# Overlapping the attention mixer's last turns with the start of the FFN: new SBUF and PSUM placement for mixer tensors, and the hand-over on all queues

A Trainium2 kernel in raw Bass, reviewed for correctness before it was run.

## The reference

~~~python
import numpy as np
import jax
import jax.numpy as jnp
def _softmax(x, axis=-1):
    return jax.nn.softmax(x, axis=axis)
def _gelu(x):
    return jax.nn.gelu(x, approximate=True)
def _silu(x):
    return jax.nn.silu(x)
def _sigmoid(x):
    return jax.nn.sigmoid(x)
def _layernorm(x, axis=-1, eps=1e-05):
    m = jnp.mean(x, axis=axis, keepdims=True)
    v = jnp.var(x, axis=axis, keepdims=True)
    return (x - m) / jnp.sqrt(v + eps)
def _scatter_add(tgt, idx, src, axis=0):
    return tgt.at[idx].add(src)
def _segment_sum(src, seg, n):
    return jax.ops.segment_sum(src, seg, n)
kernel_name = 'mk_xattn_ffn_d1_seqx_r4_9cdcb7'
def setup_inputs(seed: int=0):
    np.random.seed(seed)
    _w = jnp.asarray
    def _rec_inputs():
        import jax
        import jax.numpy as jnp
        _rk = jax.random.key(seed)
        x = -0.0003929 + 0.9999 * jax.random.normal(jax.random.fold_in(_rk, 1), (16, 128, 1024), jnp.float32)
        _lenS = 128 - jax.random.randint(jax.random.fold_in(_rk, 7), (16,), 0, max(1, 128 // 4) + 1, jnp.int32)
        _lenS2 = 128 - jax.random.randint(jax.random.fold_in(_rk, 8), (16,), 0, max(1, 128 // 4) + 1, jnp.int32)
        _ctx_4096P = jax.random.normal(jax.random.fold_in(_rk, 11), (16, 16, 1024), jnp.float32)
        _ctx_4096c = jax.random.dirichlet(jax.random.fold_in(_rk, 511), 0.3 * jnp.ones((16,), jnp.float32), (16, 128))
        _ctx_4096t = jnp.einsum('bsk,bkd->bsd', _ctx_4096c, _ctx_4096P)
        _ctx_4096t = _ctx_4096t * jax.lax.rsqrt(jnp.mean(jnp.square(_ctx_4096t)) + 1e-12) * 0.953939
        ctx_4096 = 2.81802e-05 + 1.00001 * (_ctx_4096t + 0.3 * jax.random.normal(jax.random.fold_in(_rk, 611), (16, 128, 1024), jnp.float32))
        return (x, ctx_4096)
    x, ctx_4096 = _rec_inputs()
    def _L0_xattn_setup():
        import jax, jax.numpy as jnp
        import numpy as np
        EMB_DIM = 128
        HEADS = 8
        key = jax.random.key(seed)
        kq, kk, kv = jax.random.split(key, 3)
        B, C, N = (8, EMB_DIM, 1024)
        q = jax.random.normal(kq, (B, C, N), dtype=jnp.float32)
        k = jax.random.normal(kk, (B, C, N), dtype=jnp.float32)
        v = jax.random.normal(kv, (B, C, N), dtype=jnp.float32)
        return {'q': q, 'k': k, 'v': v}
    _L0_xattn_all = _L0_xattn_setup()
    _L0_xattn_in = {k: v for k, v in _L0_xattn_all.items() if k in ()}
    del _L0_xattn_all
    def _L0_ffn_setup():
        import jax, jax.numpy as jnp
        import numpy as np
        NF4 = jnp.array([-1.0, -0.6961928009986877, -0.5250730514526367, -0.39491748809814453, -0.28444138169288635, -0.18477343022823334, -0.09105003625154495, 0.0, 0.07958029955625534, 0.16093020141124725, 0.24611230194568634, 0.33791524171829224, 0.44070982933044434, 0.5626170039176941, 0.7229568362236023, 1.0], dtype=jnp.float32)
        BLOCK = 64
        def dequant_nf4(codes, scales):
            out_dim, in_dim = codes.shape
            vals = NF4[codes].reshape(out_dim, in_dim // BLOCK, BLOCK)
            return (vals * scales[:, :, None]).reshape(out_dim, in_dim)
        key = jax.random.key(seed)
        ks = jax.random.split(key, 7)
        H, I = (1024, 2752)
        B, S = (4, 512)
        return {'x': jax.random.normal(ks[0], (B, S, H), dtype=jnp.float32), 'gate_codes': jax.random.randint(ks[1], (I, H), 0, 16, dtype=jnp.int32), 'gate_scales': jax.random.uniform(ks[2], (I, H // BLOCK), dtype=jnp.float32) * 0.02, 'up_codes': jax.random.randint(ks[3], (I, H), 0, 16, dtype=jnp.int32), 'up_scales': jax.random.uniform(ks[4], (I, H // BLOCK), dtype=jnp.float32) * 0.02, 'down_codes': jax.random.randint(ks[5], (H, I), 0, 16, dtype=jnp.int32), 'down_scales': jax.random.uniform(ks[6], (H, I // BLOCK), dtype=jnp.float32) * 0.02}
    _L0_ffn_all = _L0_ffn_setup()
    _L0_ffn_in = {k: v for k, v in _L0_ffn_all.items() if k in ('gate_codes', 'gate_scales', 'up_codes', 'up_scales', 'down_codes', 'down_scales')}
    del _L0_ffn_all
    return {'x': x, 'ctx_4096': ctx_4096, 'L0_ffn_gate_codes': _L0_ffn_in['gate_codes'], 'L0_ffn_gate_scales': _L0_ffn_in['gate_scales'], 'L0_ffn_up_codes': _L0_ffn_in['up_codes'], 'L0_ffn_up_scales': _L0_ffn_in['up_scales'], 'L0_ffn_down_codes': _L0_ffn_in['down_codes'], 'L0_ffn_down_scales': _L0_ffn_in['down_scales']}
def reference(x, ctx_4096, L0_ffn_gate_codes, L0_ffn_gate_scales, L0_ffn_up_codes, L0_ffn_up_scales, L0_ffn_down_codes, L0_ffn_down_scales):
    import jax
    import jax.numpy as jnp
    def _L0_xattn_ref(q, k, v):
        import jax, jax.numpy as jnp
        import numpy as np
        EMB_DIM = 128
        HEADS = 8
        B, C, N = q.shape
        H = HEADS
        dh = C // H
        qh = q.transpose(0, 2, 1).reshape(B, N, H, dh)
        kh = k.transpose(0, 2, 1).reshape(B, N, H, dh)
        vh = v.transpose(0, 2, 1).reshape(B, N, H, dh)
        qh = jax.nn.softmax(qh, axis=3)
        kh = jax.nn.softmax(kh, axis=1)
        kvs = jnp.einsum('bnhd,bnhe->bhde', kh, vh)
        out = jnp.einsum('bnhd,bhde->bnhe', qh, kvs)
        return out.transpose(0, 2, 3, 1).reshape(B, C, N)
    def _L0_ffn_ref(x, gate_codes, gate_scales, up_codes, up_scales, down_codes, down_scales):
        import jax, jax.numpy as jnp
        import numpy as np
        NF4 = jnp.array([-1.0, -0.6961928009986877, -0.5250730514526367, -0.39491748809814453, -0.28444138169288635, -0.18477343022823334, -0.09105003625154495, 0.0, 0.07958029955625534, 0.16093020141124725, 0.24611230194568634, 0.33791524171829224, 0.44070982933044434, 0.5626170039176941, 0.7229568362236023, 1.0], dtype=jnp.float32)
        BLOCK = 64
        def dequant_nf4(codes, scales):
            out_dim, in_dim = codes.shape
            vals = NF4[codes].reshape(out_dim, in_dim // BLOCK, BLOCK)
            return (vals * scales[:, :, None]).reshape(out_dim, in_dim)
        Wg = dequant_nf4(gate_codes, gate_scales)
        Wu = dequant_nf4(up_codes, up_scales)
        Wd = dequant_nf4(down_codes, down_scales)
        gate = jnp.einsum('bsh,ih->bsi', x, Wg)
        up = jnp.einsum('bsh,ih->bsi', x, Wu)
        inter = jax.nn.silu(gate) * up
        return jnp.einsum('bsi,hi->bsh', inter, Wd)
    x = x + _L0_xattn_ref(_layernorm(x, axis=-1), ctx_4096, ctx_4096)
    x = x + _L0_ffn_ref(_layernorm(x, axis=-1), L0_ffn_gate_codes, L0_ffn_gate_scales, L0_ffn_up_codes, L0_ffn_up_scales, L0_ffn_down_codes, L0_ffn_down_scales)
    return x
_drawn_inputs = setup_inputs
def setup_inputs(seed=0):
    import zlib
    import numpy as np
    out = dict(_drawn_inputs(seed))
    spreads = {}
    factors = {'L0_ffn_gate_scales': 8.0, 'L0_ffn_up_scales': 8.0, 'L0_ffn_down_scales': 8.0}
    for name, (base, spread) in spreads.items():
        noise = np.random.default_rng([zlib.crc32(name.encode()), seed]).standard_normal(out[name].shape)
        drawn = base * np.exp(spread * noise) if base else spread * noise
        out[name] = jnp.asarray(drawn.astype(out[name].dtype))
    for name, factor in factors.items():
        out[name] = (out[name] * factor).astype(out[name].dtype)
    return out
~~~

## The kernel before

This version passed the check below.

Parts that the change does not touch are left out, as marked.

~~~python
from contextlib import ExitStack
import concourse.bass as bass
from concourse import mybir
F32 = mybir.dt.float32
F32R = mybir.dt.float32r
I32 = mybir.dt.int32
BF16 = mybir.dt.bfloat16
ALU = mybir.AluOpType
ACT = mybir.ActivationFunctionType
AX = mybir.AxisListType
P = 128
HEADS = 8
BLOCK = 64
EPS = 1e-5
WIDE = 512
XS = 4
LR = 4
LINES = [(0.30380716919898987, 1.1266502141952515), (0.1301555633544922, 0.12570476531982422),
         (0.09966795146465302, 0.014562471769750118), (0.09105003625154495, 0.0),
         (0.08134990185499191, -0.0017696022987365723), (0.09180294722318649, -0.02929653413593769),
         (0.12190717458724976, -0.16882604360580444), (0.2770431637763977, -1.2163453102111816)]
CENTRE = 7.0
# ... lines 23 to 27 left out
class Steps:
    def __init__(self, sem):
        self.sem, self.base, self.local = sem, 0, 0
    def mark(self, ins):
        ins.then_inc(self.sem, 1)
        self.local += 1
        return self.base + self.local
    def enter(self, p, per, first=0):
        start = self.base + self.local - first * per
        self.base, self.local, self.start, self.per = p * per + start, 0, start, per
    def leave(self, end):
        assert self.local == self.per, (self.local, self.per)
        self.base, self.local = self.start + end * self.per, 0
# ... lines 41 to 43 left out
def xattn_ffn(nc, x, ctx, gu_codes, gu_scales, d_codes, d_scales, out):
    B, C, N = x.shape
    T = B * C
    GU = gu_codes.shape[0]
    KT = d_codes.shape[0]
    HT = N // P
    TB = T // WIDE
    TT = T // P
    HALF = P // 2
    QT = WIDE // P
    FULL = KT - 1
    ITEM = HT * P
    assert C == P and ITEM == N and GU == 2 * FULL + 1 and N == 2 * WIDE and T == TB * WIDE
    assert QT == XS and B % XS == 0 and B >= 2 * XS and FULL % 2 == 1 and TB == 4
    NI = GU + KT
    x1_dram = nc.dram_tensor("x1_scratch", (B, P, N), F32).ap()
    wd_dram = nc.dram_tensor("wd_scratch", (KT, P, N), F32).ap()
    inter_dram = nc.dram_tensor("inter_scratch", (TT, P, KT, P), F32).ap()
    with ExitStack() as st:
        def sb(name, shape, dt):
            return st.enter_context(nc.sbuf_tensor(name, shape, dt))
        def sem(name):
            return st.enter_context(nc.semaphore(name))
        R1 = sb("R1", [P, 2 * HT * T], F32R)
        R2 = sb("R2", [P, 8 * ITEM], F32R)
        F = sb("F", [P, 15 * N], F32)
        ident = sb("ident", [P, P], F32)
        headmask = sb("headmask", [P, P], F32)
        headsel = sb("headsel", [P, HEADS], F32)
        halfneg = sb("halfneg", [P, 1], F32)
        one = sb("one", [P, 1], F32)
# ... lines 75 to 81 left out
        rstd2 = sb("rstd2", [P, 1], F32)
        nmr = sb("nmr", [P, 1], F32)
        nmr2 = sb("nmr2", [P, 1], F32)
        nkmax = sb("nkmax", [P, 1], F32)
        ksum = sb("ksum", [P, 1], F32)
        rksum = [sb(f"rksum{s}", [P, 1], F32) for s in range(2)]
        rden = sb("rden", [P, HT * HEADS], F32)
        kvs = sb("kvs", [P, P], F32)
        banks = [st.enter_context(nc.psum_tensor(f"bank{i}", [P, 2, WIDE], F32)) for i in range(4)]
        xh, xl = [R1[:, :].rearrange("p (b q t n) -> p b q t n", b=TB, q=2, t=HT)[:, :, q] for q in range(2)]
        wgu = R2[:, :].rearrange("p (s q g n) -> p s q g n", s=2, q=2, g=2)
        def f(i, n=1):
            return F[:, i * N:(i + n) * N]
        codes = [f(0).bitcast(I32), f(1).bitcast(I32)]
        scales = [f(2), f(3)]
        code7 = [f(4).bitcast(BF16)[:, s * N:(s + 1) * N] for s in range(2)]
        lines = [f(5 + i) for i in range(LR)]
        low, high = f(9), f(10)
        w = [f(11), f(12)]
        silu = [F[:, 13 * N + s * WIDE:13 * N + (s + 1) * WIDE] for s in range(2)]
        inter = [F[:, 14 * N + s * WIDE:14 * N + (s + 1) * WIDE] for s in range(2)]
        xs, cs = [f(13), f(10), f(0), f(12)], [f(14), f(1)]
        x1 = [f(2), f(3)]
        expq = [f(4), f(11)]
        expk, expkT, ctxT, x2, rdenw = [f(5 + i) for i in range(5)]
        pAttn, pX2T, pCtxT = [banks[i][:, :, :].rearrange("p a n -> p (a n)") for i in range(3)]
        pRdenT, pExpkT = pAttn, pCtxT
        pDen = banks[3][:, 0, 0:HT * HEADS]
        pKV = banks[3][:, 1, 0:P]
        HW = KT * WIDE
        IT = KT * P
        wdh, wdl = [R1[:, 0:2 * HW].rearrange("p (k q n) -> p k q n", k=KT, q=2)[:, :, q] for q in range(2)]
        WB = 2 * HT * WIDE // (2 * WIDE)
        ih = [R2[:, 0:IT], R1[:, 2 * HW:2 * HW + IT]]
        il = [R1[:, 2 * HW + IT:2 * HW + 2 * IT], R1[:, 2 * HW + 2 * IT:2 * HW + 3 * IT]]
        FS = 15
        rest = [IT, IT + WIDE, 5 * ITEM, 5 * ITEM + WIDE, 7 * ITEM, 7 * ITEM + WIDE, 4 * ITEM]
        stage = [F[:, k * WIDE:(k + 1) * WIDE] for k in range(FS)] + \
                [R2[:, a:a + WIDE].bitcast(F32) for a in rest]
        it = [F[:, FS * WIDE + s * IT:FS * WIDE + (s + 1) * IT] for s in range(2)]
        free = FS * WIDE + 2 * IT
        xo = [F[:, free + s * WIDE:free + (s + 1) * WIDE] for s in range(2)]
        yo = [F[:, free + (2 + s) * WIDE:free + (3 + s) * WIDE] for s in range(2)]
        assert 2 * HW + 3 * IT <= 2 * HT * T and IT + 2 * WIDE <= 4 * ITEM and FS + len(rest) == KT
        assert free >= 13 * N and free + 4 * WIDE <= 15 * N and IT <= 4 * ITEM
        GROUPS = [(0, 4), (4, 8), (8, 12), (12, FS), (FS, FS + 2), (FS + 2, FS + 4), (FS + 4, FS + 6), (FS + 6, KT)]
        consts_ready = sem("consts_ready")
        x_in = [sem(f"x_in{s}") for s in range(XS)]
        ctx_in = [sem(f"ctx_in{s}") for s in range(2)]
        x1_free = [sem(f"x1_free{s}") for s in range(2)]
        veps_ready, rstd_ready, nmr_ready = sem("veps_ready"), sem("rstd_ready"), sem("nmr_ready")
        veps2_ready, rstd2_ready, nmr2_ready = sem("veps2_ready"), sem("rstd2_ready"), sem("nmr2_ready")
        kmax_ready, expq_ready, expk_ready = sem("kmax_ready"), sem("expq_ready"), sem("expk_ready")
        ctx_turned, ctxT_ready = sem("ctx_turned"), sem("ctxT_ready")
        expk_turned, expkT_ready = sem("expk_turned"), sem("expkT_ready")
        den_done, rden_ready, rdenw_ready = sem("den_done"), sem("rden_ready"), sem("rdenw_ready")
        rksum_ready, rden_turned = sem("rksum_ready"), sem("rden_turned")
        kv_done, kvs_ready, softq_ready = sem("kv_done"), sem("kvs_ready"), sem("softq_ready")
        attn_done, x1_ready, x2_ready = sem("attn_done"), sem("x1_ready"), sem("x2_ready")
        x2_turned, xh_ready, xl_ready = sem("x2_turned"), sem("xh_ready"), sem("xl_ready")
        codes_in = [sem(f"codes_in{s}") for s in range(2)]
        scales_in = [sem(f"scales_in{s}") for s in range(2)]
        code7_ready, line_ready, lines_merged = sem("code7_ready"), sem("line_ready"), sem("lines_merged")
        w_ready, wh_ready, wl_ready = sem("w_ready"), sem("wh_ready"), sem("wl_ready")
        wd_stored = [sem(f"wd_stored{s}") for s in range(2)]
        gate_done, up_done, silu_ready = sem("gate_done"), sem("up_done"), sem("silu_ready")
        blocks_done = sem("blocks_done")
        up_copied = sem("up_copied")
        inter_stored = [sem(f"inter_stored{s}") for s in range(2)]
# ... lines 151 to 161 left out
        NCONST = 3
        LOOPS = B // XS - 1
        PAIRS = FULL // 2
        TILES = 2 * TT
        def batch(p, k, d):
            if isinstance(p, int) and not 0 <= p * XS + k - d < B:
                return None
            return Batch(p, k - d)
        def mixer(engine, turn, stages, before=None, after=None, first=0):
            for k in range(first, XS):
                turn(0, k)
# ... lines 173 to 181 left out
        def tokens_of(v, b):
            cols = slice(b.xslot * P, (b.xslot + 1) * P)
            if isinstance(b.n, int):
                return v[:, b.xround, :, cols]
            return v[:, bass.ds(b.xround, 1), :, cols].rearrange("p o t n -> p (o t) n")
        block = st.enter_context(nc.Block())
        @block.sync
        def _(sp):
            def load_codes(n, slot, src):
                sp.dma_start(codes[slot], src).then_inc(codes_in[slot], 16)
            def load_scales(n, slot, src):
                sp.dma_start(scales[slot], src.unsqueeze(1).to_broadcast([2, BLOCK, ITEM])).then_inc(scales_in[slot], 16)
            def at(a, i):
                return a[i] if isinstance(i, int) else a[bass.ds(i, 1)].rearrange("o p n -> (o p) n")
            def load_item(n, slot, cod, scl, i):
                wait(sp, code7_ready, n - 1)
                load_codes(n, slot, at(cod, i))
                wait(sp, w_ready, n - 1)
                load_scales(n, slot, at(scl, i))
            def load_x(b):
                sp.dma_start(xs[b.xslot], at(x, b.n)).then_inc(x_in[b.xslot], 16)
            def load_ctx(b):
                sp.dma_start(cs[b.slot], at(ctx, b.n)).then_inc(ctx_in[b.slot], 16)
            load_item(0, 0, gu_codes, gu_scales, 0)
            load_item(1, 1, gu_codes, gu_scales, 1)
            def mixer_turn(p, k):
                b, old = batch(p, k, 0), batch(p, k, XS)
                if old:
                    sp.wait_ge(x1_ready, old.n + 1)
                if b and batch(p, k, 2):
                    load_x(b)
                    sp.wait_ge(ctx_turned, b.n - 1)
                    sp.wait_ge(expk_ready, b.n - 1)
                    load_ctx(b)
                if old:
                    sp.dma_start(at(x1_dram, old.n), x1[old.slot]).then_inc(x1_free[old.slot], 16)
            load_x(Batch(0, 0))
            load_ctx(Batch(0, 0))
            sp.wait_ge(code7_ready, 2)
            load_ctx(Batch(0, 1))
            sp.wait_ge(w_ready, 2)
            load_x(Batch(0, 1))
            sp.wait_ge(wl_ready, 2)
            mixer(sp, mixer_turn, XS + 1)
            sp.wait_ge(xl_ready, B)
            for s in range(2):
                sp.wait_ge(x1_free[s], 16 + B // 2 * 16)
            load_item(2, 0, d_codes, d_scales, 0)
            load_item(3, 1, gu_codes, gu_scales, 2)
            def store_block(c, tb, rows=None):
                s = tb % 2
                sp.wait_ge(blocks_done, c * TB + tb + 1 + TB)
                if rows is None:
                    dst = inter_dram[tb * QT:(tb + 1) * QT, :, bass.ds(c, 1), :].rearrange("q p o n -> p (q o) n")
                    sp.dma_start(dst, inter[s].rearrange("p (q n) -> p q n", q=QT)).then_inc(inter_stored[s], 16)
                    return
                for a in range(2):
                    dst = inter_dram[tb * QT:(tb + 1) * QT, a * HALF:(a + 1) * HALF, c, :].rearrange("q p n -> p q n")
                    sp.dma_start(dst, inter[s][0:HALF, :].rearrange("p (q n) -> p q n", q=QT)).then_inc(inter_stored[s], 16)
            def store_wd(c, par):
                sp.wait_ge(w_ready, c * 3 + 3)
                sp.dma_start(at(wd_dram, c), w[par]).then_inc(wd_stored[par], 16)
            with sp.Fori(0, PAIRS) as p:
                for j in range(2):
                    c = p * 2 + j
                    n = p * 6 + 2 + 3 * j
                    load_item(n + 2, j, gu_codes, gu_scales, c * 2 + 3)
                    store_wd(c, j)
                    store_block(c, 0)
                    load_item(n + 3, 1 - j, d_codes, d_scales, c + 1)
                    store_block(c, 1)
                    load_item(n + 4, j, gu_codes, gu_scales, c * 2 + 4)
                    store_block(c, 2)
                    store_block(c, 3)
# ... lines 256 to 264 left out
            def load_tile(t, slot, half, cols=(0, KT)):
# ... lines 266 to 268 left out
                dst = it[slot][:, a * P:b * P].rearrange("p (k n) -> p k n", n=P)
                src = inter_dram[t] if isinstance(t, int) else \
                    inter_dram[bass.ds(t, 1)].rearrange("o p k n -> (o p) k n")
                sp.dma_start(dst, src[:, a:b, :]).then_inc(inter_in[slot], 16)
# ... lines 273 to 277 left out
            sp.wait_ge(code7_ready, NI)
            sp.wait_ge(wd_stored[0], 16 * (FULL // 2 + 1))
            sp.wait_ge(wd_stored[1], 16 * (FULL // 2))
            load_stage(0, 0)
            sp.wait_ge(w_ready, NI)
# ... lines 283 to 285 left out
            load_stage(0, 2)
            sp.wait_ge(wd_stored[0], 16 * (FULL // 2 + 2))
            for s in range(2):
                sp.wait_ge(inter_stored[s], 16 * 2 * FS)
# ... lines 290 to 294 left out
            store_block(FULL, 1, HALF)
            sp.wait_ge(up_done, FULL * TB)
            load_stage(0, 4)
            load_stage(0, 5)
            store_block(FULL, 2, HALF)
            load_stage(0, 6)
            store_block(FULL, 3, HALF)
            sp.wait_ge(gate_done, TB * KT)
            load_stage(0, 7)
            for s in range(2):
                sp.wait_ge(inter_stored[s], 16 * (2 * FULL + 4))
            for t in range(2):
                sp.dma_start(it[t][:, FS * P:].rearrange("p (k n) -> p k n", n=P),
# ... lines 308 to 336 left out
        def _(pool):
# ... lines 338 to 343 left out
            D = P // HEADS
            for a, cols in ((headmask[:, :].rearrange("p (h d) -> p h d", h=HEADS), D), (headsel[:, :].unsqueeze(2), 1)):
# ... lines 346 to 348 left out
                nc.gpsimd.affine_select(out=a, in_=a, compare_op=ALU.is_ge, fill=0.0, base=D - 1,
                                        pattern=[[D, HEADS], [0, cols]], channel_multiplier=-1).then_inc(consts_ready, 1)
            def power(src_ready, n, dst, src, ready):
                pool.wait_ge(src_ready, n + 1)
                nc.gpsimd.tensor_tensor(dst, src, halfneg[:, :], ALU.pow).then_inc(ready, 1)
            def mixer_turn(p, k):
                a, b, c = batch(p, k, 0), batch(p, k, 3), batch(p, k, 1)
                if a:
                    wait(pool, expq_ready, a.n)
                    power(veps_ready, a.n, rstd[:, :], veps[:, :], rstd_ready)
                if b:
                    wait(pool, x2_ready, b.n)
                    power(veps2_ready, b.n, rstd2[:, :], veps2[:, :], rstd2_ready)
                if c:
                    pool.wait_ge(rden_ready, c.n + 1)
                    wait(pool, rden_turned, c.n)
                    nc.gpsimd.tensor_tensor(rdenw.rearrange("p (t d) -> p t d", d=D),
                                            rden[:, :].unsqueeze(2).to_broadcast([P, HT * HEADS, D]),
                                            one[:, :].unsqueeze(2).to_broadcast([P, HT * HEADS, D]),
                                            ALU.mult).then_inc(rdenw_ready, 1)
            mixer(pool, mixer_turn, 4)
        def lines_of(act, n, s, middle=None):
            act.wait_ge(code7_ready, n + 1)
            for q in range(8):
# ... lines 373 to 377 left out
                nc.scalar.activation(lines[q % LR], code7[s], ACT.Copy, bias=offset, scale=slope).then_inc(line_ready, 1)
                if q == LR - 1 and middle:
                    middle()
        @block.scalar
        def _(act):
            def hi_of(n, s, c, g, par):
                act.wait_ge(w_ready, n + 1)
                wait(act, up_done, (c - 1) * TB)
                nc.scalar.activation(wgu[:, par, 0, g], w[s], ACT.Copy).then_inc(wh_ready, 1)
            def mixer_turn(p, k):
                a, b, c = batch(p, k, 0), batch(p, k, 3), batch(p, k, 2)
                if a:
                    act.wait_ge(nmr_ready, a.n + 1)
                    wait(act, attn_done, a.n - 1)
                    nc.scalar.activation(expq[a.slot], xs[a.xslot], ACT.Exp, bias=nmr[:, :], scale=rstd[:, :]).then_inc(expq_ready, 1)
                    act.wait_ge(kmax_ready, a.n + 1)
                    wait(act, expk_turned, a.n)
                    wait(act, rksum_ready, a.n)
                    nc.scalar.activation(expk, cs[a.slot], ACT.Exp, bias=nkmax[:, :], accum_out=ksum[:, :]).then_inc(expk_ready, 1)
                if b:
                    act.wait_ge(x2_turned, b.n + 1)
                    nc.scalar.copy(tokens_of(xh, b), pX2T.rearrange("p (t n) -> p t n", t=HT)).then_inc(xh_ready, 1)
                if a:
                    act.wait_ge(ctx_turned, a.n + 1)
                    wait(act, kv_done, a.n)
                    nc.scalar.copy(ctxT, pCtxT).then_inc(ctxT_ready, 1)
                    act.wait_ge(expk_turned, a.n + 1)
                    nc.scalar.copy(expkT, pExpkT).then_inc(expkT_ready, 1)
                if c:
                    act.wait_ge(nmr2_ready, c.n + 1)
                    nc.scalar.activation(x2, x1[c.slot], ACT.Identity, bias=nmr2[:, :], scale=rstd2[:, :]).then_inc(x2_ready, 1)
            lines_of(act, 0, 0)
            lines_of(act, 1, 1, lambda: hi_of(0, 0, 0, 0, 0))
            hi_of(1, 1, 0, 1, 0)
            mixer(act, mixer_turn, 4)
            def silu_of(c, tb):
                act.wait_ge(gate_done, c * TB + tb + 1)
                act.wait_ge(blocks_done, c * TB + tb - 1 + TB)
                nc.scalar.activation(silu[tb % 2], banks[tb][:, 0, :], ACT.Silu).then_inc(silu_ready, 1)
            def chunk_pair(p):
                for j in range(2):
                    c = p * 2 + j
                    n = p * 6 + 2 + 3 * j
                    lines_of(act, n, j)
                    silu_of(c, 0)
                    lines_of(act, n + 1, 1 - j)
                    silu_of(c, 1)
                    lines_of(act, n + 2, j, lambda: hi_of(n + 1, 1 - j, c + 1, 0, 1 - j))
                    hi_of(n + 2, j, c + 1, 1, 1 - j)
                    silu_of(c, 2)
                    silu_of(c, 3)
            chunk_pair(0)
            with act.Fori(1, PAIRS) as p:
                chunk_pair(p)
            c = FULL - 1
            lines_of(act, NI - 3, 0)
            silu_of(c, 0)
            lines_of(act, NI - 2, 1)
            hi_of(NI - 2, 1, FULL, 0, 1)
            silu_of(c, 1)
            lines_of(act, NI - 1, 0)
            silu_of(c, 2)
            silu_of(c, 3)
            def last_block(tb):
                s = tb % 2
                act.wait_ge(gate_done, FULL * TB + tb + 1)
                act.wait_ge(blocks_done, FULL * TB + tb - 1 + TB)
                nc.scalar.activation(silu[s][0:HALF, :], banks[tb][0:HALF, 0, :], ACT.Silu).then_inc(silu_ready, 1)
                act.wait_ge(inter_stored[s], 16 * (2 * FULL + 2 * (tb // 2)))
                nc.scalar.copy(inter[s][0:HALF, :], banks[tb][HALF:P, 0, :]).then_inc(up_copied, 1)
            def split_weights(half, a=0, b=KT):
                for k in range(a, b):
                    for g, first_last in enumerate(GROUPS):
# ... lines 451 to 464 left out
            act.wait_ge(inter_in[0], 16)
            act.wait_ge(up_done, FULL * TB)
            nc.scalar.copy(ih[0][:, 0:FS * P], it[0][:, 0:FS * P]).then_inc(ih_first, 1)
            last_block(3)
# ... lines 469 to 485 left out
        def _(dve):
# ... lines 487 to 489 left out
            for i in range(TB):
                nc.vector.memset(bn[:, 0, i:i + 1], 0.0).then_inc(blocks_done, 1)
            for s in range(2):
                nc.vector.memset(bn[:, 1, s:s + 1], 0.0).then_inc(x1_free[s], 16)
            def centre(n, s):
                dve.wait_ge(codes_in[s], centre_round(n))
                nc.vector.tensor_scalar(code7[s], codes[s], CENTRE, None, ALU.subtract).then_inc(code7_ready, 1)
            def centre_round(n):
                return 16 * (n // 2 + 1)
            def merge(n, s, round_, middle=None, w_free=None):
                at = lambda q: lines[q % LR]
                vt = nc.vector
# ... lines 502 to 520 left out
                vt.tensor_tensor(w[s], w[s], scales[s], ALU.mult).then_inc(w_ready, 1)
            def lo_of(m, s, g, par):
                dve.wait_ge(wh_ready, m + 1)
                nc.vector.tensor_tensor(wgu[:, par, 1, g], w[s], wgu[:, par, 0, g].bitcast(F32), ALU.subtract).then_inc(wl_ready, 1)
            centre(0, 0)
            merge(0, 0, 16, lambda: centre(1, 1))
# ... lines 527 to 530 left out
            def stats(src, bn_, mv_, veps_, ready):
# ... lines 532 to 535 left out
                nc.vector.tensor_scalar(veps_[:, :], mv_[:, 1:2], EPS, None, ALU.add).then_inc(ready, 1)
            def mixer_turn(p, k):
                a, b, c, d, e = [batch(p, k, i) for i in range(5)]
                if a:
                    dve.wait_ge(x_in[a.xslot], (a.xround + 1) * 16)
                    stats(xs[a.xslot], bn, mv, veps, veps_ready)
                if d:
                    dve.wait_ge(attn_done, d.n + 1)
                    dve.wait_ge(x1_free[d.slot], (d.round + 1) * 16)
                    nc.vector.tensor_tensor(x1[d.slot], xs[d.xslot], pAttn, ALU.add).then_inc(x1_ready, 1)
                    dve.wait_ge(x1_ready, d.n + 1)
                    stats(x1[d.slot], bn2, mv2, veps2, veps2_ready)
                if a:
                    dve.wait_ge(rstd_ready, a.n + 1)
                    nc.vector.scalar_tensor_tensor(nmr[:, :], mv[:, 0:1], -1.0, rstd[:, :], ALU.mult, ALU.mult).then_inc(nmr_ready, 1)
                if c:
                    dve.wait_ge(kv_done, c.n + 1)
                    dve.wait_ge(rksum_ready, c.n + 1)
                    nc.vector.scalar_tensor_tensor(kvs[:, :], pKV, rksum[c.slot][:, :], headmask[:, :], ALU.mult, ALU.mult).then_inc(kvs_ready, 1)
                if b:
                    dve.wait_ge(expk_ready, b.n + 1)
                    nc.vector.reciprocal(rksum[b.slot][:, :], ksum[:, :]).then_inc(rksum_ready, 1)
                if c:
                    dve.wait_ge(rden_turned, c.n + 1)
                    nc.vector.tensor_tensor(expq[c.slot], expq[c.slot], pRdenT, ALU.mult).then_inc(softq_ready, 1)
                if a:
                    dve.wait_ge(ctx_in[a.slot], (a.round + 1) * 16)
                    nc.vector.tensor_reduce(nkmax[:, :], cs[a.slot], AX.X, ALU.max, negate=True).then_inc(kmax_ready, 1)
                if d:
                    dve.wait_ge(rstd2_ready, d.n + 1)
                    nc.vector.scalar_tensor_tensor(nmr2[:, :], mv2[:, 0:1], -1.0, rstd2[:, :], ALU.mult, ALU.mult).then_inc(nmr2_ready, 1)
                if e:
                    dve.wait_ge(xh_ready, e.n + 1)
                    h, l = (tokens_of(v, e) for v in (xh, xl))
                    nc.vector.tensor_tensor(l, pX2T.rearrange("p (t n) -> p t n", t=HT), h.bitcast(F32), ALU.subtract).then_inc(xl_ready, 1)
                if b:
                    dve.wait_ge(den_done, b.n + 1)
                    nc.vector.reciprocal(rden[:, :], pDen).then_inc(rden_ready, 1)
            dve.wait_ge(consts_ready, NCONST)
            mixer_turn(0, 0)
            dve.wait_ge(w_ready, 2)
            lo_of(1, 1, 1, 0)
            mixer(dve, mixer_turn, 5, lambda p: own.enter(p, XS * 2), lambda: own.leave(LOOPS), first=1)
            def block_out(c, tb):
                dve.wait_ge(silu_ready, c * TB + tb + 1)
                dve.wait_ge(up_done, c * TB + tb + 1)
                wait(dve, inter_stored[tb % 2], c * 32 + 16 * (tb // 2))
                nc.vector.tensor_tensor(inter[tb % 2], silu[tb % 2], banks[tb][:, 1, :], ALU.mult).then_inc(blocks_done, 1)
            centre(2, 0)
            def chunk_pair(p):
                for j in range(2):
                    c = p * 2 + j
                    n = p * 6 + 2 + 3 * j
                    def centre_in(k, s):
                        dve.wait_ge(codes_in[s], p * 48 + 16 * (k // 2 + 1))
                        nc.vector.tensor_scalar(code7[s], codes[s], CENTRE, None, ALU.subtract).then_inc(code7_ready, 1)
                    def round_in(k):
                        return p * 48 + 16 * (k // 2 + 1)
                    k = 2 + 3 * j
                    merge(n, j, round_in(k), lambda: centre_in(k + 1, 1 - j))
                    block_out(c, 0)
                    merge(n + 1, 1 - j, round_in(k + 1), lambda: centre_in(k + 2, j))
                    block_out(c, 1)
                    def middle():
                        dve.wait_ge(w_ready, n + 2)
                        lo_of(c * 2 + 2, 1 - j, 0, 1 - j)
                        centre_in(k + 3, 1 - j)
                    merge(n + 2, j, round_in(k + 2), middle, (wd_stored[j], p * 16 + 16))
                    dve.wait_ge(w_ready, n + 3)
                    lo_of(c * 2 + 3, j, 1, 1 - j)
                    block_out(c, 2)
                    block_out(c, 3)
            chunk_pair(0)
            with dve.Fori(1, PAIRS) as p:
                own.enter(p, 6, first=1)
                chunk_pair(p)
            own.leave(PAIRS)
            c = FULL - 1
            def centre_last(n, s):
                dve.wait_ge(codes_in[s], 16 * (n // 2 + 1))
                nc.vector.tensor_scalar(code7[s], codes[s], CENTRE, None, ALU.subtract).then_inc(code7_ready, 1)
            merge(NI - 3, 0, 16 * ((NI - 3) // 2 + 1), lambda: centre_last(NI - 2, 1))
            block_out(c, 0)
            merge(NI - 2, 1, 16 * ((NI - 2) // 2 + 1), lambda: centre_last(NI - 1, 0))
            dve.wait_ge(w_ready, NI - 1)
            lo_of(2 * FULL, 1, 0, 1)
            block_out(c, 1)
            merge(NI - 1, 0, 16 * ((NI - 1) // 2 + 1), None, (wd_stored[0], 16 * (FULL // 2 + 1)))
            block_out(c, 2)
            block_out(c, 3)
            def last_block(tb):
                s = tb % 2
                dve.wait_ge(silu_ready, FULL * TB + tb + 1)
                dve.wait_ge(up_copied, tb + 1)
                nc.vector.tensor_tensor(inter[s][0:HALF, :], inter[s][0:HALF, :], silu[s][0:HALF, :], ALU.mult).then_inc(blocks_done, 1)
            def split_weights(half, a=0, b=KT):
                for k in range(a, b):
                    dve.wait_ge(wdh_ready, half * KT + k + 1)
                    nc.vector.tensor_tensor(wdl[:, k, :], stage[k], wdh[:, k, :].bitcast(F32), ALU.subtract).then_inc(wdl_ready, 1)
            def lo_of_tile(slot, a=0, b=FULL):
                cols = slice(a * P, b * P)
                return nc.vector.tensor_tensor(il[slot][:, cols], it[slot][:, cols], ih[slot].bitcast(F32)[:, cols], ALU.subtract)
# ... lines 638 to 645 left out
            def tile_out(g, slot, uses):
                dve.wait_ge(down_step, (g + 1) * KT)
                dve.wait_ge(x1_in[slot], uses)
                wait(dve, y_stored[slot], uses - 16)
                nc.vector.tensor_tensor(yo[slot], xo[slot], banks[slot][:, 0, :], ALU.add).then_inc(y_ready, 1)
            for tb, (a, b) in enumerate(((0, WB // 2), (WB // 2, WB + WB // 2), (0, 0), (WB + WB // 2, FS))):
                last_block(tb)
# ... lines 653 to 681 left out
        def _(pe):
            def turn_tiles(dst, src):
                for t in range(HT):
                    i = pe.transpose(dst[:, t * P:(t + 1) * P], src[:, t * P:(t + 1) * P], ident[:, :])
                return i
            def mixer_turn(p, k):
                a, b, c = [batch(p, k, i) for i in range(3)]
                if a:
                    pe.wait_ge(ctx_in[a.slot], (a.round + 1) * 16)
                    wait(pe, expkT_ready, a.n)
                    turn_tiles(pCtxT, cs[a.slot]).then_inc(ctx_turned, 1)
                if b:
                    pe.wait_ge(rdenw_ready, b.n + 1)
                    wait(pe, x1_ready, b.n)
                    turn_tiles(pRdenT, rdenw).then_inc(rden_turned, 1)
                if a:
                    pe.wait_ge(expq_ready, a.n + 1)
                    wait(pe, rden_ready, a.n)
                    for t in range(HT):
                        i = pe.matmul(pDen[:, t * HEADS:(t + 1) * HEADS], expq[a.slot][:, t * P:(t + 1) * P], headsel[:, :],
                                      start=True, stop=True)
                    i.then_inc(den_done, 1)
                    pe.wait_ge(expk_ready, a.n + 1)
                    pe.wait_ge(ctxT_ready, a.n + 1)
                    turn_tiles(pExpkT, expk).then_inc(expk_turned, 1)
                if b:
                    pe.wait_ge(kvs_ready, b.n + 1)
                    pe.wait_ge(softq_ready, b.n + 1)
                    for h in range(2):
                        i = pe.matmul(pAttn[:, h * WIDE:(h + 1) * WIDE], kvs[:, :], expq[b.slot][:, h * WIDE:(h + 1) * WIDE],
                                      start=True, stop=True)
                    i.then_inc(attn_done, 1)
                if a:
                    pe.wait_ge(expkT_ready, a.n + 1)
                    wait(pe, kvs_ready, a.n)
                    for t in range(HT):
                        i = pe.matmul(pKV, expkT[:, t * P:(t + 1) * P], ctxT[:, t * P:(t + 1) * P],
                                      start=(t == 0), stop=(t == HT - 1))
                    i.then_inc(kv_done, 1)
                if c:
                    pe.wait_ge(x2_ready, c.n + 1)
                    wait(pe, xl_ready, c.n)
                    turn_tiles(pX2T, x2).then_inc(x2_turned, 1)
            pe.wait_ge(consts_ready, NCONST)
            mixer(pe, mixer_turn, 3)
            def products(dst, par, g, tb):
                for t in range(HT):
                    hi, lo = (wgu[:, par, q, g, t * P:(t + 1) * P] for q in range(2))
                    pe.matmul(dst, hi, xh[:, tb, t, :], start=(t == 0), stop=False)
                    pe.matmul(dst, hi, xl[:, tb, t, :], start=False, stop=False)
                    i = pe.matmul(dst, lo, xh[:, tb, t, :], start=False, stop=(t == HT - 1))
                return i
            def chunk(c, par):
                for tb in range(TB):
                    pe.wait_ge(blocks_done, c * TB + tb + 1)
                    if tb == 0:
                        pe.wait_ge(wl_ready, c * 2 + 1)
                    products(banks[tb][:, 0, :], par, 0, tb).then_inc(gate_done, 1)
                    if tb == 0:
                        pe.wait_ge(wl_ready, c * 2 + 2)
                    products(banks[tb][:, 1, :], par, 1, tb).then_inc(up_done, 1)
            pe.wait_ge(xl_ready, B)
            with pe.Fori(0, PAIRS) as p:
                for j in range(2):
                    chunk(p * 2 + j, j)
            chunk(FULL - 1, 0)
            for tb in range(TB):
                pe.wait_ge(blocks_done, FULL * TB + tb + 1)
                pe.wait_ge(wl_ready, GU)
                products(banks[tb][:, 0, :], 1, 0, tb).then_inc(gate_done, 1)
            def tile(g, slot, half, first=False, k0=0):
                pe.wait_ge(il_ready, g + 1)
                wait(pe, y_ready, g - 1)
                dst = banks[slot][:, 0, :]
                for k in range(k0, KT):
                    if first:
                        pe.wait_ge(wdl_ready, half * KT + k + 1)
                    h, l = (v[slot][:, k * P:(k + 1) * P] for v in (ih, il))
                    if k < FULL:
                        pe.matmul(dst, h, wdh[:, k, :], start=(k == 0), stop=False)
                        pe.matmul(dst, h, wdl[:, k, :], start=False, stop=False)
                        i = pe.matmul(dst, l, wdh[:, k, :], start=False, stop=False)
                    else:
                        pe.matmul(dst, h, wdh[:, k, :], start=False, stop=False)
                        i = pe.matmul(dst, h, wdl[:, k, :], start=False, stop=True)
                    i.then_inc(down_step, k0 + 1 if k == k0 else 1)
            def first_part(t):
                dst, h, l = banks[t][:, 0, :], ih[t], il[t]
                pe.wait_ge(blocks_done, FULL * TB + TB + t + 1)
                pe.wait_ge(ih_first, t + 1)
                for k in range(FS):
# ... lines 773 to 791 left out
def kernel(x, ctx_4096, L0_ffn_gate_codes, L0_ffn_gate_scales, L0_ffn_up_codes, L0_ffn_up_scales,
# ... lines 793 to 797 left out
    I, H = L0_ffn_gate_codes.shape
# ... lines 799 to 820 left out
    for name, a in arrays.items():
        ins[f"in_{name}"] = np.ascontiguousarray(a)
        args.append(nc.dram_tensor(f"in_{name}", a.shape, mybir.dt.from_np(a.dtype), kind="ExternalInput").ap())
    out = nc.dram_tensor("out_y", x.shape, F32, kind="ExternalOutput").ap()
# ... lines 825 to 828 left out
~~~

## The change

The change removes the bubble between the attention mixer and the FFN. The last mixer turns on the sync, scalar, vector and tensor queues are pulled out of `mixer(...)` and interleaved with the first FFN weight item after the mixer (loads, `lines_of`, `centre`, `merge`) and with the first gate product. For this, `x2`, `rdenw` and `xs[1]` change F slots, and the mixer's PSUM views are permuted so that `banks[0]` is free first. Chunk 0 is issued by hand on the tensor queue, and the loop then covers chunks 1 to 20.

~~~diff
--- before.py
+++ after.py
@@ -99,16 +99,16 @@
         low, high = f(9), f(10)
         w = [f(11), f(12)]
         silu = [F[:, 13 * N + s * WIDE:13 * N + (s + 1) * WIDE] for s in range(2)]
         inter = [F[:, 14 * N + s * WIDE:14 * N + (s + 1) * WIDE] for s in range(2)]
-        xs, cs = [f(13), f(10), f(0), f(12)], [f(14), f(1)]
+        xs, cs = [f(13), f(9), f(0), f(12)], [f(14), f(1)]
         x1 = [f(2), f(3)]
         expq = [f(4), f(11)]
-        expk, expkT, ctxT, x2, rdenw = [f(5 + i) for i in range(5)]
-        pAttn, pX2T, pCtxT = [banks[i][:, :, :].rearrange("p a n -> p (a n)") for i in range(3)]
+        expk, expkT, ctxT, rdenw, x2 = f(5), f(6), f(7), f(8), f(10)
+        pCtxT, pAttn, pX2T = [banks[i][:, :, :].rearrange("p a n -> p (a n)") for i in (0, 2, 3)]
         pRdenT, pExpkT = pAttn, pCtxT
-        pDen = banks[3][:, 0, 0:HT * HEADS]
-        pKV = banks[3][:, 1, 0:P]
+        pDen = banks[1][:, 0, 0:HT * HEADS]
+        pKV = banks[1][:, 1, 0:P]
         HW = KT * WIDE
         IT = KT * P
         wdh, wdl = [R1[:, 0:2 * HW].rearrange("p (k q n) -> p k q n", k=KT, q=2)[:, :, q] for q in range(2)]
         WB = 2 * HT * WIDE // (2 * WIDE)
@@ -221,14 +221,20 @@
             load_ctx(Batch(0, 1))
             sp.wait_ge(w_ready, 2)
             load_x(Batch(0, 1))
             sp.wait_ge(wl_ready, 2)
-            mixer(sp, mixer_turn, XS + 1)
-            sp.wait_ge(xl_ready, B)
-            for s in range(2):
-                sp.wait_ge(x1_free[s], 16 + B // 2 * 16)
-            load_item(2, 0, d_codes, d_scales, 0)
-            load_item(3, 1, gu_codes, gu_scales, 2)
+            mixer(sp, mixer_turn, XS)
+            load_codes(2, 0, d_codes[0])
+            sp.wait_ge(ctx_turned, B)
+            sp.wait_ge(expk_ready, B)
+            load_codes(3, 1, gu_codes[2])
+            sp.wait_ge(x1_free[0], 16 + B // 2 * 16)
+            sp.wait_ge(x2_ready, B - 1)
+            load_scales(2, 0, d_scales[0])
+            mixer_turn(LOOPS, 2 * XS - 1)
+            sp.wait_ge(x1_free[1], 16 + B // 2 * 16)
+            sp.wait_ge(x2_ready, B)
+            load_scales(3, 1, gu_scales[2])
             def store_block(c, tb, rows=None):
                 s = tb % 2
                 sp.wait_ge(blocks_done, c * TB + tb + 1 + TB)
                 if rows is None:
@@ -408,26 +414,33 @@
                     nc.scalar.activation(x2, x1[c.slot], ACT.Identity, bias=nmr2[:, :], scale=rstd2[:, :]).then_inc(x2_ready, 1)
             lines_of(act, 0, 0)
             lines_of(act, 1, 1, lambda: hi_of(0, 0, 0, 0, 0))
             hi_of(1, 1, 0, 1, 0)
-            mixer(act, mixer_turn, 4)
+            mixer(act, mixer_turn, 2)
             def silu_of(c, tb):
                 act.wait_ge(gate_done, c * TB + tb + 1)
                 act.wait_ge(blocks_done, c * TB + tb - 1 + TB)
                 nc.scalar.activation(silu[tb % 2], banks[tb][:, 0, :], ACT.Silu).then_inc(silu_ready, 1)
-            def chunk_pair(p):
+            def chunk_pair(p, first=0):
                 for j in range(2):
                     c = p * 2 + j
                     n = p * 6 + 2 + 3 * j
-                    lines_of(act, n, j)
+                    if j >= first:
+                        lines_of(act, n, j)
                     silu_of(c, 0)
                     lines_of(act, n + 1, 1 - j)
                     silu_of(c, 1)
                     lines_of(act, n + 2, j, lambda: hi_of(n + 1, 1 - j, c + 1, 0, 1 - j))
                     hi_of(n + 2, j, c + 1, 1, 1 - j)
                     silu_of(c, 2)
                     silu_of(c, 3)
-            chunk_pair(0)
+            def last_turns():
+                mixer_turn(LOOPS, XS + 1)
+                mixer_turn(LOOPS, XS + 2)
+            act.wait_ge(kv_done, B)
+            act.wait_ge(rden_turned, B)
+            lines_of(act, 2, 0, last_turns)
+            chunk_pair(0, 1)
             with act.Fori(1, PAIRS) as p:
                 chunk_pair(p)
             c = FULL - 1
             lines_of(act, NI - 3, 0)
@@ -574,15 +587,16 @@
             dve.wait_ge(consts_ready, NCONST)
             mixer_turn(0, 0)
             dve.wait_ge(w_ready, 2)
             lo_of(1, 1, 1, 0)
-            mixer(dve, mixer_turn, 5, lambda p: own.enter(p, XS * 2), lambda: own.leave(LOOPS), first=1)
+            mixer(dve, mixer_turn, 3, lambda p: own.enter(p, XS * 2), lambda: own.leave(LOOPS), first=1)
             def block_out(c, tb):
                 dve.wait_ge(silu_ready, c * TB + tb + 1)
                 dve.wait_ge(up_done, c * TB + tb + 1)
                 wait(dve, inter_stored[tb % 2], c * 32 + 16 * (tb // 2))
                 nc.vector.tensor_tensor(inter[tb % 2], silu[tb % 2], banks[tb][:, 1, :], ALU.mult).then_inc(blocks_done, 1)
             centre(2, 0)
+            mixer_turn(LOOPS, XS + 2)
             def chunk_pair(p):
                 for j in range(2):
                     c = p * 2 + j
                     n = p * 6 + 2 + 3 * j
@@ -591,9 +605,13 @@
                         nc.vector.tensor_scalar(code7[s], codes[s], CENTRE, None, ALU.subtract).then_inc(code7_ready, 1)
                     def round_in(k):
                         return p * 48 + 16 * (k // 2 + 1)
                     k = 2 + 3 * j
-                    merge(n, j, round_in(k), lambda: centre_in(k + 1, 1 - j))
+                    def start():
+                        if isinstance(n, int) and n == 2:
+                            mixer_turn(LOOPS, XS + 3)
+                        centre_in(k + 1, 1 - j)
+                    merge(n, j, round_in(k), start)
                     block_out(c, 0)
                     merge(n + 1, 1 - j, round_in(k + 1), lambda: centre_in(k + 2, j))
                     block_out(c, 1)
                     def middle():
@@ -722,30 +740,42 @@
                     pe.wait_ge(x2_ready, c.n + 1)
                     wait(pe, xl_ready, c.n)
                     turn_tiles(pX2T, x2).then_inc(x2_turned, 1)
             pe.wait_ge(consts_ready, NCONST)
-            mixer(pe, mixer_turn, 3)
+            mixer(pe, mixer_turn, 2)
             def products(dst, par, g, tb):
                 for t in range(HT):
                     hi, lo = (wgu[:, par, q, g, t * P:(t + 1) * P] for q in range(2))
                     pe.matmul(dst, hi, xh[:, tb, t, :], start=(t == 0), stop=False)
                     pe.matmul(dst, hi, xl[:, tb, t, :], start=False, stop=False)
                     i = pe.matmul(dst, lo, xh[:, tb, t, :], start=False, stop=(t == HT - 1))
                 return i
-            def chunk(c, par):
-                for tb in range(TB):
-                    pe.wait_ge(blocks_done, c * TB + tb + 1)
-                    if tb == 0:
-                        pe.wait_ge(wl_ready, c * 2 + 1)
-                    products(banks[tb][:, 0, :], par, 0, tb).then_inc(gate_done, 1)
-                    if tb == 0:
-                        pe.wait_ge(wl_ready, c * 2 + 2)
-                    products(banks[tb][:, 1, :], par, 1, tb).then_inc(up_done, 1)
+            def gate(c, par, tb):
+                pe.wait_ge(blocks_done, c * TB + tb + 1)
+                if tb == 0:
+                    pe.wait_ge(wl_ready, c * 2 + 1)
+                products(banks[tb][:, 0, :], par, 0, tb).then_inc(gate_done, 1)
+            def up(c, par, tb):
+                if tb == 0:
+                    pe.wait_ge(wl_ready, c * 2 + 2)
+                products(banks[tb][:, 1, :], par, 1, tb).then_inc(up_done, 1)
+            def chunk(c, par, first=0):
+                for tb in range(first, TB):
+                    gate(c, par, tb)
+                    up(c, par, tb)
+            pe.wait_ge(xl_ready, QT)
+            pe.wait_ge(expkT_ready, B)
+            gate(0, 0, 0)
+            mixer_turn(LOOPS, XS + 1)
+            up(0, 0, 0)
+            pe.wait_ge(rden_ready, B)
+            pe.wait_ge(kvs_ready, B)
+            pe.wait_ge(x1_ready, B)
             pe.wait_ge(xl_ready, B)
+            chunk(0, 0, 1)
             with pe.Fori(0, PAIRS) as p:
                 for j in range(2):
-                    chunk(p * 2 + j, j)
-            chunk(FULL - 1, 0)
+                    chunk(p * 2 + (1 + j), 1 - j)
             for tb in range(TB):
                 pe.wait_ge(blocks_done, FULL * TB + tb + 1)
                 pe.wait_ge(wl_ready, GU)
                 products(banks[tb][:, 0, :], 1, 0, tb).then_inc(gate_done, 1)
~~~

## The check

The check is the build for the chip, then a run in the instruction-level simulator with its race detector on. The run must end, and the outputs must be finite and agree with the reference within bounds. The ways it can end:

A. it passes
B. a data race: two accesses to the same memory (SBUF, PSUM or DRAM) that nothing orders, a PSUM bank conflict among them
C. a semaphore race: a wait that different increments can meet, or an increment or clear that is not ordered with a wait and can change what the wait sees
D. deadlock or hang: instructions wait on each other for ever, whether the build finds the cycle, the simulator stops, or the run times out
E. NaN or inf turns up in an output or on the way
F. wrong values: finite, but they differ from the reference by more than the check allows
G. a read of memory that was never written or still holds another tile's data, or an access out of bounds
H. the build refuses the kernel: no space, an operand or instruction that the hardware rules do not allow, or a check of the builder such as low-precision accumulation
I. the chip stops the program with an error

## The review, before the run

Sizes: B=16, LOOPS=3, FULL=21, PAIRS=10. Turn t means `p*XS+k`. The body of `mixer` is not shown. The old stage counts and `mixer_turn(LOOPS, 2 * XS - 1)` fit a tail of stages−1 turns starting at t=16.

**Turn coverage.**
- Sync runs 16–18 in the tail, then 19 by hand.
- Scalar runs 16, then 17 and 18 in `last_turns`.
- Vector runs 16 and 17, then 18 after `centre(2, 0)`, then 19 inside `merge`.
- Tensor runs 16, then 17 after `gate(0, 0, 0)`.
- Every turn runs once. Turn 19 on vector has only `e`=15, so it makes no `stats` call and no `own` mark, and `own.enter(p, 6, first=1)` still balances.

**Cross-engine cycle.**
- Vector's `centre(2, 0)` needs `codes_in[0]`≥32. Sync issues that load after `x1_ready`≥15, which vector gives in turn 17.
- Scalar's `lines_of(2)` needs `code7_ready` 3, `kv_done` 16 and `rden_turned` 16. All come from tensor turns 15–16 and `centre(2, 0)`.
- Vector turn 18 gives `nmr2_ready` 16 before it waits for `xh_ready` 15. Scalar turn 17 gives `xh_ready` 15 before it waits for `nmr2_ready` 16.
- Tensor turn 17 needs `x2_ready` 16 and `xl_ready` 15, and both are then available. `x2_turned` 16 releases scalar turn 18, whose `xh_ready` 16 releases vector turn 19.
- Lines 0–3 are issued before `last_turns`, so the first half of `merge(2)` can proceed. No cycle found.

**SBUF reuse.**
- `codes[0]`=f(0) was `xs[2]` (batch 14). Its last read is in vector turn 17, and sync waited for `x1_ready`≥15.
- `codes[1]`=f(1) was `cs[1]` (batch 15). The waits on `ctx_turned` and `expk_ready` at 16 cover it; `nkmax` precedes `expk` through `kmax_ready`.
- `scales[0]` and `scales[1]` reuse `x1`. Each `x1_free` reaches 16+8·16=144, and `x2_ready` 15 or 16 covers scalar's read.
- `code7[0]` overlays `expq[0]` (batch 14). Vector waited for `attn_done` 15 in turn 17.
- `lines` f(5..8) overlay `expk`, `expkT`, `ctxT` and `rdenw`. `kv_done` 16 and `rden_turned` 16 cover all four.
- `w[0]`=f(11) overlays `expq[1]`, covered by `attn_done` 16 in turn 18. `w[1]`=f(12) was `xs[3]`, last read in turn 18.
- `low`=f(9) was `xs[1]` (batch 13), finished in turn 16. At the start, `load_x(Batch(0, 1))` still follows `w_ready` 2.
- During the mixer all F slots are distinct.

**Least trusted: `x2` on `high`=f(10).** Scalar writes `x2` for batch 15 while vector may be in the first half of `merge(2)`. If that half used `high` as a temporary, it would race with tensor's transpose. The body of `merge` is hidden. The eight `LINES` split into a min of 0–3 and a max of 4–7. One `own` mark per merge (six per pair) fits a chained fold with `high` first written from lines 4 and 5. Scalar issues those lines only after `last_turns`, so after `x2_turned` 16. Under that reading the write is ordered wherever `middle` sits.

**PSUM.**
- `gate(0, 0, 0)` writes `banks[0]` (`pCtxT`/`pExpkT`) after `expkT_ready` 16, the last scalar read.
- `banks[1]` is covered by `rden_ready` and `kvs_ready` 16, `banks[2]` by `x1_ready` 16, and `banks[3]` by `xl_ready` 16. All are waited for before `chunk(0, 0, 1)`.
- Turn 17 writes `banks[3]` after `xl_ready` 15, so the batch 14 reads are finished.
- `pDen` and `pKV` stay in separate 2 KiB banks, and every first product of a group still has `start=(t == 0)`.

**First gate operands.** tb=0 reads batches 0–3, covered by `pe.wait_ge(xl_ready, QT)`. Late writes go to `xround` 3, a disjoint block of R1. `wgu` par 0 is complete through `wl_ready` 1 and 2.

**Chunk loop.** `chunk(p * 2 + (1 + j), 1 - j)` gives chunks 1..20 with odd on par 1 and even on par 0, matching `hi_of` and `lo_of`. Scalar skips only its duplicate `lines_of(2)`, through `first=1` on pair 0.

**Semaphores.** Each new wait is on a count raised in order by one engine, or on the full DMA total. No numeric operation changes.

Chances: A 0.86, B 0.06, C 0.01, D 0.03, E 0.005, F 0.015, G 0.01, H 0.005, I 0.005.

Forecast: A

## The result

The version passed the check.

## Which parts matter

Each of these was run through the same check:

- the change without its part at lines 225 to 412 (from `mixer(sp, mixer_turn, XS + 1)`) of the kernel before: deadlocked ("DeadlockException: Deadlock detected! / simulate(): machine quiescent with 9 timeline(s) still parked — deadlock: /   core 0 I-157: parked on SemWait { wait: SyncWait { sync_type: semaphore, id: 131, ant_name: Some("x1_ready"), wait_mode: sem_ge_imm, wait_value: Some(16), wait_reg: None }, receive_overhead_ns: 0 }")
- the change without its part at lines 429 to 578 (from `chunk_pair(0)`) of the kernel before: deadlocked ("DeadlockException: Deadlock detected! / simulate(): machine quiescent with 8 timeline(s) still parked — deadlock: /   core 0 I-167: parked on SemWait { wait: SyncWait { sync_type: semaphore, id: 132, ant_name: Some("x2_ready"), wait_mode: sem_ge_imm, wait_value: Some(16), wait_reg: None }, receive_overhead_ns: 0 }")
- the change without its part at lines 726 to 747 (from `mixer(pe, mixer_turn, 3)`) of the kernel before: passed the check

## Why

The change moves the mixer's last turns past the point where FFN work begins, so it rests on four queues agreeing about order. Turn t below means `p*XS+k`, with B=16 and LOOPS=3; the body of `mixer` is not printed.

**Sync against vector.** Vector runs `centre(2, 0)` first and `mixer_turn(LOOPS, XS + 2)` (turn 18) after it. `centre(2, 0)` needs `codes_in[0]` at 32, and turn 18 brings `x1_ready` to 16. The new sync order issues `load_codes(2, 0, d_codes[0])` after `mixer(sp, mixer_turn, XS)`, whose last turn needs only `x1_ready` 15, which vector gives in turn 17.

The run without the part at lines 225 to 412 bears this out. That part also holds scalar's old `mixer(act, mixer_turn, 4)`, so this call is back in that run too; the cycle below needs only sync and vector.
- On sync, the old `mixer(sp, mixer_turn, XS + 1)` ends in turn 19, which waits for `x1_ready` 16. It stands before `load_item(2, 0, d_codes, d_scales, 0)`.
- On vector, `centre(2, 0)` stands before turn 18.
- Sync therefore waits for vector's turn 18, while vector waits for sync's load.

The tool reported a wait on `x1_ready` with value 16. It does not name the queue, but by the code sync is the one that stands there. By the code, putting turn 19 before the load is enough to close the cycle.

**Scalar's last turns.** `mixer(act, mixer_turn, 2)` stops after turn 16, so `last_turns` must supply 17 and 18. Turn 17 writes batch 15's `x2` and brings `x2_ready` to 16.

Without the part at lines 429 to 578, scalar goes from turn 16 straight into `chunk_pair(0)`. That part also holds vector's old mixer call with 5 stages, so in that run vector meets turn 18 before `centre(2, 0)`. Nothing then raises `x2_ready` to 16. Tensor's turn 17 and sync's `sp.wait_ge(x2_ready, B)` both need it, and the tool reported that wait. Vector's turn 18 also waits in vain for `xh_ready` 15.

In the full version the exchange closes. Vector's turn 18 gives `nmr2_ready` 16 before it waits for `xh_ready` 15. Scalar's turn 17 gives `xh_ready` 15 before it waits for `nmr2_ready` 16.

**Tensor's early gate.** The run without the part at lines 726 to 747 passed. Starting the gate early is therefore not needed for correctness given the other parts, and the full version passed with it.
- `gate(0, 0, 0)` writes `banks[0]`, the new place of `pCtxT` and `pExpkT`, after `pe.wait_ge(expkT_ready, B)`.
- Its `xh` and `xl` operands are batches 0 to 3, held by `pe.wait_ge(xl_ready, QT)`.
- `pe.wait_ge(xl_ready, B)` covers `banks[3]` before `chunk(0, 0, 1)`. Vector raises it in turn 19, after its turn 18 read of `banks[2]`.

Some new waits repeat orders that tensor already has. Turn 15 already waited for `expkT_ready` 16, and turn 16 for `kvs_ready` 16. Dropping any of them alone is not run.

**Moved tensors.** The new slots and banks were never reverted alone (not run). By reading, the old `x2` in f(8) would share `lines[3]`, which scalar fills before `last_turns`. The old `pAttn` in `banks[0]` could be overwritten by the early gate before vector's turn 18 read it.

**Not settled.** `x2` now shares f(10) with `high`, and the body of `merge` is left out. Scalar issues lines 4 to 7 only after turn 18, which waits for `x2_turned` 16. A first write of `high` that needs those lines is therefore ordered. The race detector's silence agrees, but no printed line shows that first write.

## On a chip

No timing is shown, so whether the overlap shortens the kernel on a chip is open. The early gate can run while other engines use other PSUM banks, which the Trainium skill's page "PSUM — Partial Sum Buffer" reports as running clean on trn2. This kernel itself has no chip run shown.

## The review in hindsight

The forecast was right. The step that decided it was the trace of the cross-engine cycle: `codes_in[0]` released by `x1_ready` 15 rather than 16, and the exchange of `nmr2_ready` 16 and `xh_ready` 15 between vector's turn 18 and scalar's turn 17. Both deadlocked runs break that chain, one at the sync load and one at scalar's missing turns.

Counting every turn on the four changed queues was the other useful step. The second deadlocked run is the case where scalar's count falls short.

Two gaps are real but harmless. The SBUF list leaves out `silu` on f(13) and `inter` on f(14), which were `xs[0]` and `cs[0]`. It also names only `code7[0]` over `expq[0]`, though both halves of `code7` lie in f(4). The PSUM paragraph credits each bank to its own explicit wait without noting that `expkT_ready` and `kvs_ready` at 16 were already waited for in tensor's turns 15 and 16.

Naming `x2` on `high` as the least trusted place was fair, and the review said that its argument there rested on an inferred `merge`.

## What to carry to other kernels

When a pipeline's tail is cut out of its loop on several queues and placed among later work, count that each queue still runs every turn once. A queue that stops short can leave a count that nobody raises. Then check each hand-placed turn against the loads around it: a load that an earlier instruction on the consumer queue needs must not stand behind a wait on a later turn of that same queue. Here both kinds of mismatch between queues ended in deadlock.
